# A change to a kernel

A Trainium2 kernel in Tile for eight cores. Each change is traced through the code before it is run; then its result is given, and at the end why.

## The inputs

From the reference program:

~~~python
kernel_name = 'mk_audio_tower_d1_tok_audfeat2048_r4_64c16b'
~~~

The reference program's inputs, by name, type and shape, before any split over the cores:

~~~text
x: bfloat16 [64, 96, 512]
L0_attn_Wq: bfloat16 [2048, 512]
L0_attn_Wk: bfloat16 [512, 512]
L0_attn_Wv: bfloat16 [512, 512]
L0_attn_Wo: bfloat16 [512, 2048]
L0_attn_qn_w: bfloat16 [128]
L0_attn_kn_w: bfloat16 [128]
L0_ffn_w1: bfloat16 [1408, 512]
L0_ffn_w2: bfloat16 [1408, 512]
L0_ffn_w3: bfloat16 [512, 1408]
~~~

## The kernel

This version passes the check below.

~~~python
import numpy as np
import concourse.tile as tile
from concourse import mybir
F32 = mybir.dt.float32
BF = mybir.dt.bfloat16
F16 = mybir.dt.float16
I32 = mybir.dt.int32
AF = mybir.ActivationFunctionType
OP = mybir.AluOpType
AX = mybir.AxisListType
GRP = [list(range(8))]
R8 = ("core_a", "core_b", "hbm")
def input_shard_spec():
    return {
        "x": (R8, None, None),
        "L0_attn_Wq": (R8, None),
        "L0_attn_Wk": (("core_a", "core_b"), "hbm"),
        "L0_attn_Wv": (R8, None),
        "L0_attn_Wo": (None, R8),
        "L0_ffn_w1": ("hbm", ("core_a", "core_b")),
        "L0_ffn_w2": ("hbm", ("core_a", "core_b")),
        "L0_ffn_w3": (R8, None),
    }
def _rope_tab():
    inv = 1.0 / 10000.0 ** (np.arange(0, 128, 2, dtype=np.float32) / 128)
    f = (np.arange(32, dtype=np.float32)[None, :] * inv[:, None]).astype(np.float32)
    c, s = np.cos(f), np.sin(f)
    m = np.zeros((128, 32, 2), np.float32)
    m[0:64, :, 0], m[0:64, :, 1] = c, s
    m[64:128, :, 0], m[64:128, :, 1] = -s, c
    return m
def kernel(tc, ins, outs):
    import ml_dtypes
    nc = tc.nc
    bf = ml_dtypes.bfloat16
    rope_d = nc.inline_tensor(_rope_tab().reshape(128, 64).astype(np.float16), name="ropec")
    ident_np = np.zeros((128, 256), np.float32)
    ident_np[:, 0:128] = np.eye(128)
    ident_np[:, 128:256] = 2 * np.eye(128)
    ident_d = nc.inline_tensor(ident_np.astype(bf), name="identc")
    mk = np.zeros((32, 640), np.float32)
    for t in range(32):
        mk[t, t:128:32] = 1.0
        for r in range(16):
            mk[t, 128 + 32 * r + t + 1 : 128 + 32 * r + 32] = -3.0e38
    mask_d = nc.inline_tensor(mk.astype(bf), name="maskc")
    bo = np.zeros((128, 4), np.float32)
    for b in range(4):
        bo[32 * b : 32 * b + 32, b] = 1.0
    bo_d = nc.inline_tensor(bo.astype(bf), name="blkones")
    x = ins["x"]
    out = outs[0]
    from contextlib import ExitStack
    with ExitStack() as es:
        cp = es.enter_context(tc.sbuf_pool(name="cp", bufs=1))
        wk = es.enter_context(tc.sbuf_pool(name="wk", bufs=2))
        psS = es.enter_context(tc.psum_pool(name="psS", bufs=2))
        psG = es.enter_context(tc.psum_pool(name="psG", bufs=2))
        def bigps(name, dt=F32, n=512):
            return psS.tile([128, 2, n], dt, name=name, tag="S")
        def psA(shape, name, dt=F32):
            return psG.tile(shape, dt, name=name, tag="GA")
        def psB(shape, name, dt=F32):
            return psG.tile(shape, dt, name=name, tag="GB")
        PS = (psA, psB)
        wu = cp.tile([128, 1], F32, name="wu")
        nc.vector.memset(wu[:], 0.0)
        wu2 = cp.tile([128, 1], F32, name="wu2")
        nc.scalar.activation(wu2[:], wu[:], AF.Exp)
        ident = cp.tile([128, 2, 128], BF, name="ident")
        mask = cp.tile([32, 640], BF, name="mask")
        bones = cp.tile([128, 4], BF, name="bones")
        rtab = cp.tile([128, 32, 2], F16, name="rtab")
        rdiag = cp.tile([128, 64], F16, name="rdiag")
        rope = cp.tile([128, 32, 2, 64], F16, name="rope")
        ropev = rope[:].rearrange("p t a f -> p t (a f)")
        ones = cp.tile([128, 128], BF, name="ones")
        nc.vector.memset(ones[:], 1.0)
        onesf = cp.tile([128, 128], F32, name="onesf")
        nc.vector.memset(onesf[:], 1.0)
        om = cp.tile([128, 128], BF, name="om")
        nc.vector.memset(om[:], 1.0 / 512)
        nhalf = cp.tile([128, 16], F32, name="nhalf")
        nc.vector.memset(nhalf[:], -0.5)
        vT = cp.tile([128, 4, 8, 33], BF, name="vT")
        nc.vector.memset(vT[:, :, :, 32:33], 1.0)
        pg = cp.tile([128, 4], F32, name="pg")
        nc.vector.memset(pg[:], 0.0)
        xt = cp.tile([128, 2, 3, 512], BF, name="xt")
        xq, xk, xv = xt[:, :, 0, :], xt[:, :, 1, :], xt[:, :, 2, :]
        wqn = cp.tile([128, 2, 512], BF, name="wqn", tag="wq")
        wkn = cp.tile([128, 256], BF, name="wkn")
        wvn = cp.tile([64, 512], BF, name="wvn")
        w12n = cp.tile([88, 2, 8, 128], BF, name="w12n")
        won = cp.tile([128, 4, 256], BF, name="won", tag="wo")
        nw = cp.tile([128, 2], BF, name="nw")
        def ldx(b, eng):
            g, i = divmod(b, 4)
            eng.dma_start(out=xt[32 * i : 32 * i + 32, g], in_=x[b].rearrange("(w c) t -> c w t", w=3))
        ldx(0, nc.sync)
        ldx(1, nc.scalar)
        for b in range(2, 8):
            ldx(b, nc.sync)
        nc.scalar.dma_start(out=wqn[:], in_=ins["L0_attn_Wq"].rearrange("(a p) f -> p a f", p=128))
        nc.scalar.dma_start(out=ident[:], in_=ident_d[:, :].rearrange("p (a f) -> p a f", a=2))
        nc.scalar.dma_start(out=wkn[:], in_=ins["L0_attn_Wk"][:, :])
        nc.scalar.dma_start(out=wvn[:], in_=ins["L0_attn_Wv"][:, :])
        nc.sync.dma_start(out=bones[:], in_=bo_d[:, :])
        nc.sync.dma_start(out=won[:], in_=ins["L0_attn_Wo"].rearrange("(a p) f -> p a f", p=128))
        nc.sync.dma_start(out=rtab[:], in_=rope_d[:, :].rearrange("p (t a) -> p t a", a=2))
        nc.sync.dma_start(out=nw[:, 0:1], in_=ins["L0_attn_qn_w"].rearrange("(p o) -> p o", o=1))
        nc.sync.dma_start(out=nw[:, 1:2], in_=ins["L0_attn_kn_w"].rearrange("(p o) -> p o", o=1))
        nc.sync.dma_start(out=mask[:], in_=mask_d[:, :])
        I = ident[:, 0, :]
        I2 = ident[:, 1, :]
        Ih = cp.tile([128, 128], F16, name="Ih")
        nw1 = cp.tile([128, 2], F32, name="nw1")
        mA = cp.tile([128, 1536], BF, name="mA", tag="mA")
        eA = cp.tile([128, 8, 1536], BF, name="eA")
        mG = cp.tile([128, 4], F32, name="mG")
        eG = cp.tile([128, 8, 4], F32, name="eG")
        mO = cp.tile([128, 2, 512], BF, name="mO")
        eO = cp.tile([128, 8, 2, 512], BF, name="eO")
        mF1 = cp.tile([128, 704], BF, name="mF1")
        eF = [cp.tile([128, 8, 704], BF, name=f"eF{w}") for w in range(2)]
        e3 = cp.tile([128, 8, 11, 64], BF, name="e3")
        my = [[cp.tile([128, 256], BF, name=f"my{g}{h}") for h in range(2)] for g in range(2)]
        ey = [[cp.tile([128, 8, 256], BF, name=f"ey{g}{h}") for h in range(2)] for g in range(2)]
        gam = cp.tile([128, 4], F32, name="gam")
        thr = cp.tile([128, 2, 4], F32, name="thr")
        cc = es.enter_context(
            tc.collective(
                replica_groups=GRP,
                shared_outs=[eA[:], eG[:], eO[:], eF[0][:], eF[1][:], e3[:], *[t[:] for r in ey for t in r]],
                sems=10,
            )
        )
        S = cc.sems
        def bcast(e, m, sem, pat):
            inc = cc.remote_dma_broadcast_einops(e[:], m[:], remote_sem=sem, repeat=pat)
            cc.wait_inc(sem, inc, acquire=[e[:]])
        SC = float(1.0 / np.sqrt(32.0))
        hT = [cp.tile([128, 4, 128], BF, name=f"hT{g}") for g in range(2)]
        y1 = [cp.tile([128, 4, 128], F16, name=f"y1{g}") for g in range(2)]
        vv = [cp.tile([128, 4, 128], F16, name=f"v{g}") for g in range(2)]
        uq = [cp.tile([128, 80, 32], BF, name="uqA"), None]
        sq = [cp.tile([128, 80, 32], BF, name="sqA"), None]
        h2 = [cp.tile([128, 4, 128], BF, name=f"h2{g}") for g in range(2)]
        y2 = [cp.tile([128, 4, 128], F16, name=f"y2{g}") for g in range(2)]
        def warm(n, ps=psA):
            pw = ps([128, 512], "pw") if ps is not None else bigps("pw")[:, 0, :]
            for _ in range(4 * n):
                nc.tensor.matmul(pw[:, 0:128], ones[:], ones[:, 0:128], start=True, stop=True)
        def q_prep():
            pt = psB([128, 4, 256], "ptq", BF)
            for d in range(4):
                for a in range(2):
                    nc.tensor.transpose(pt[:, d, a * 128 : (a + 1) * 128], wqn[:, a, d * 128 : (d + 1) * 128], I)
            nc.vector.tensor_copy(mA[:, 0:1024], pt[:].rearrange("p d f -> p (d f)"))
        def kv_prep():
            pt = psB([128, 512], "ptk", BF)
            for d in range(2):
                nc.tensor.transpose(pt[:, d * 128 : (d + 1) * 128], wkn[:, d * 128 : (d + 1) * 128], I)
            for d in range(4):
                nc.tensor.transpose(pt[:, 256 + d * 64 : 256 + (d + 1) * 64], wvn[:, d * 128 : (d + 1) * 128], I[0:64, 0:64])
            nc.vector.tensor_copy(mA[:, 1024:1536], pt[:])
            bcast(eA, mA, S[0], "R p f -> S p R f")
            w3n = cp.tile([64, 1408], BF, name="w3n", tag="wq")
            nc.vector.memset(w12n[0:1, 0, 0, 0:1], 0.0)
            nc.vector.memset(w12n[0:1, 1, 0, 0:1], 0.0)
            nc.vector.memset(w3n[0:1, 0:1], 0.0)
            nc.sync.dma_start(out=w12n[:, 0], in_=ins["L0_ffn_w1"].rearrange("(a p) f -> p a f", p=88))
            nc.sync.dma_start(out=w12n[:, 1], in_=ins["L0_ffn_w2"].rearrange("(a p) f -> p a f", p=88))
            nc.sync.dma_start(out=w3n[:], in_=ins["L0_ffn_w3"][:, :])
            return w3n
        def rope_build():
            nc.vector.tensor_tensor(rdiag[:], ident[:, 0, 0:64], ident[:, 0, 64:128], OP.add)
            for c in range(4):
                sl = slice(8 * c, 8 * c + 8)
                nc.gpsimd.tensor_tensor(
                    rope[:, sl],
                    rdiag[:].unsqueeze(1).unsqueeze(1).to_broadcast([128, 8, 2, 64]),
                    rtab[:, sl].unsqueeze(3).to_broadcast([128, 8, 2, 64]),
                    OP.mult,
                )
        def wo_prep():
            pt = psB([128, 2, 512], "pto", BF)
            for i in range(2):
                for a in range(4):
                    nc.tensor.transpose(pt[:, i, a * 128 : (a + 1) * 128], won[:, a, i * 128 : (i + 1) * 128], I)
            nc.vector.tensor_copy(mO[:], pt[:])
            bcast(eO, mO, S[2], "R p d f -> S p R d f")
        def vtrans(g):
            pt = psB([128, 4, 128], f"ptv{g}", BF)
            for sb in range(4):
                nc.tensor.transpose(pt[:, sb, :], xv[:, g, sb * 128 : (sb + 1) * 128], I)
            nc.vector.tensor_copy(vT[:, :, 4 * g : 4 * g + 4, 0:32], pt[:].rearrange("p s (b c) -> p s b c", b=4))
        mb = cp.tile([128, 2], BF, name="mb")
        fl = cp.tile([1, 1], I32, name="fl")
        def bound():
            sx = []
            for g in range(2):
                sx.append(wk.tile([128, 2, 512], BF, name="sx", tag="qt", bufs=2))
                nc.vector.tensor_tensor(sx[g][:], xt[:, g, 0:2, :], xt[:, g, 0:2, :], OP.mult)
                yield
            pn = psA([128, 2, 2, 16], "pn")
            for g in range(2):
                for w in range(2):
                    for tb in range(4):
                        nc.tensor.matmul(pn[:, w, g, 4 * tb : 4 * tb + 4], sx[g][:, w, tb * 128 : (tb + 1) * 128], bones[:], start=True, stop=True)
            nc.vector.tensor_reduce(mb[:], pn[:].rearrange("p w g f -> p w (g f)"), AX.X, OP.max)
            yield
            pm = psA([1, 2, 128], "pmb")
            for w in range(2):
                nc.tensor.matmul(pm[:, w, :], mb[:, w : w + 1], I, start=True, stop=True)
            m2 = cp.tile([1, 2], F32, name="m2")
            nc.vector.tensor_reduce(m2[:], pm[:], AX.X, OP.max)
            m3_ = cp.tile([1, 1], F32, name="m3_")
            nc.vector.tensor_tensor(m3_[:], m2[:, 0:1], m2[:, 1:2], OP.mult)
            nc.vector.tensor_scalar(fl[:], m3_[:], 50000.0, None, OP.is_le)
            yield
        pTs, pos = {}, {}
        def s_tile(n):
            pr, sb = divmod(n, 4)
            g, i0 = divmod(2 * pr, 4)
            if sb == 0:
                pTs[pr] = wk.tile([128, 4, 2, 512], BF, name="pT")
            p = bigps("s2")
            for j in range(2):
                sl = slice(32 * (i0 + j), 32 * (i0 + j) + 32)
                nc.tensor.matmul(p[:, j, :], xk[sl, g, sb * 128 : (sb + 1) * 128], xq[sl, g, :], start=True, stop=True)
            nc.scalar.activation(pTs[pr][:, sb], p[:], AF.Exp, scale=SC)
        def pv(n):
            pr, sb = divmod(n, 4)
            g, i0 = divmod(2 * pr, 4)
            if sb == 0:
                pos[pr] = psB([128, 2, 4, 33], "po")
            po, pT = pos[pr], pTs[pr]
            for j in range(2):
                for tb in range(4):
                    first = sb == 0 and j == 0 and tb == 0
                    nc.tensor.matmul(po[:, j, tb, :], pT[:, sb, j, tb * 128 : (tb + 1) * 128], vT[:, sb, 2 * pr + j, :], start=first, stop=(sb == 3), skip_group_check=True)
            if sb == 3:
                rc = wk.tile([128, 2, 4, 1], F32, name="rc")
                nc.vector.reciprocal(rc[:], po[:, :, :, 32:33])
                for j in range(2):
                    i = i0 + j
                    nc.vector.tensor_tensor(hT[g][:, :, 32 * i : 32 * i + 32], po[:, j, :, 0:32], rc[:, j].to_broadcast([128, 4, 32]), OP.mult)
        def tok_slow(b, big=False):
            g, i = divmod(b, 4)
            qs, ks = xq[32 * i : 32 * i + 32, g, :], xk[32 * i : 32 * i + 32, g, :]
            mx = wk.tile([128, 4], F32, name="mx", bufs=1)
            for tb in range(4):
                p = bigps("s1")[:, 0, :] if big else psA([128, 512], "s1")[:]
                nc.tensor.matmul(p, qs[:, tb * 128 : (tb + 1) * 128], ks, start=True, stop=True)
                nc.vector.tensor_reduce(mx[:, tb : tb + 1], p, AX.X, OP.max, negate=True)
            dg = wk.tile([128, 4, 128], BF, name="dg", bufs=1)
            for tb in range(4):
                nc.vector.tensor_scalar(dg[:, tb, :], I, mx[:, tb : tb + 1], None, OP.mult)
            pT = wk.tile([128, 4, 512], BF, name="pTs", tag="ctx", bufs=1)
            for sb in range(4):
                p = bigps("s3")[:, 0, :] if big else psA([128, 512], "s3")[:]
                nc.tensor.matmul(p, ks[:, sb * 128 : (sb + 1) * 128], qs, start=True, stop=False)
                nc.tensor.matmul(p, ones[:], dg[:].rearrange("p a f -> p (a f)"), start=False, stop=True)
                nc.scalar.activation(pT[:, sb, :], p, AF.Exp, scale=SC)
            po = bigps("pos")[:, 0, 0:132].rearrange("p (a f) -> p a f", a=4) if big else psB([128, 4, 33], "pos")[:]
            for tb in range(4):
                for sb in range(4):
                    nc.tensor.matmul(po[:, tb, :], pT[:, sb, tb * 128 : (tb + 1) * 128], vT[:, sb, b, :], start=(sb == 0), stop=(sb == 3))
            rc = wk.tile([128, 4, 1], F32, name="rcs", bufs=1)
            nc.vector.reciprocal(rc[:], po[:, :, 32:33])
            nc.vector.tensor_tensor(hT[g][:, :, 32 * i : 32 * i + 32], po[:, :, 0:32], rc[:].to_broadcast([128, 4, 32]), OP.mult)
        def layernorm(g, src, y):
            ps = PS[g]
            pm = ps([128, 128], "pm")
            for d in range(4):
                nc.tensor.matmul(pm[:], om[:], src[:, d, :], start=(d == 0), stop=(d == 3))
            yield
            xc = wk.tile([128, 4, 128], BF, name="xc")
            nc.vector.tensor_tensor(xc[:], src[:], pm[:].unsqueeze(1).to_broadcast([128, 4, 128]), OP.subtract)
            yield
            s2 = wk.tile([128, 4, 128], BF, name="s2q")
            nc.vector.tensor_tensor(s2[:], xc[:], xc[:], OP.mult)
            yield
            pv_ = ps([128, 1], "pv")
            for d in range(4):
                nc.tensor.matmul(pv_[:], s2[:, d, :], om[:, 0:1], start=(d == 0), stop=(d == 3))
            yield
            va = wk.tile([128, 1], F32, name="va")
            nc.vector.tensor_scalar(va[:], pv_[:], 1e-5, None, OP.add)
            rs = wk.tile([128, 1], F32, name="rs")
            nc.gpsimd.tensor_tensor(rs[:], va[:], nhalf[:, 0:1], OP.pow)
            yield
            dg = wk.tile([128, 128], BF, name="dgl")
            nc.vector.tensor_scalar(dg[:], I, rs[:], None, OP.mult)
            yield
            pb = ps([128, 128], "pbl")
            nc.tensor.matmul(pb[:], ones[:], dg[:], start=True, stop=True)
            yield
            nc.vector.tensor_tensor(y[:], xc[:], pb[:].unsqueeze(1).to_broadcast([128, 4, 128]), OP.mult)
            yield
        krs, rqs = {}, {}
        def qkv(g):
            ps = PS[g]
            y = y1[g]
            if g == 1:
                uq[1] = wk.tile([128, 80, 32], BF, name="uqB", tag="pT")
                sq[1] = wk.tile([128, 80, 32], BF, name="sqB", tag="pT")
            u, s2 = uq[g], sq[g]
            st = {}
            def kchain(n):
                if n == 0:
                    pss = bigps("pssk")
                    for kg in range(4):
                        nc.tensor.matmul(pss[:, 1, kg : kg + 1], s2[:, 64 + 4 * kg : 68 + 4 * kg, :], ones[:, 0:1], start=True, stop=True)
                    for t in range(32):
                        nc.tensor.matmul(pss[:, 0, t * 16 : t * 16 + 16], ropev[:, t, :], u[:, 64:80, t], start=True, stop=True)
                    yield
                    ss = wk.tile([128, 4], F32, name="ssk")
                    nc.vector.tensor_scalar(ss[:], pss[:, 1, 0:4], 1.0 / 128, 1e-6, OP.mult, OP.add)
                    rk = wk.tile([128, 4], F32, name="rk")
                    nc.gpsimd.tensor_tensor(rk[:], ss[:], nhalf[:, 0:4], OP.pow)
                    yield
                    st["kr0"] = wk.tile([128, 16, 32], F16, name="kr0", bufs=1)
                    nc.scalar.copy(st["kr0"][:], pss[:, 0, :].rearrange("p (t h) -> p h t", h=16))
                    st["rk"] = rk
                    yield
                elif n == 1:
                    dk = wk.tile([128, 4, 128], F16, name="dk", bufs=1)
                    for kg in range(4):
                        nc.vector.tensor_scalar(dk[:, kg, :], I, st["rk"][:, kg : kg + 1], None, OP.mult)
                    st["dk"] = dk
                    yield
                else:
                    prk = bigps("prk")
                    nc.tensor.matmul(prk[:, 0, :], ones[:], st["dk"][:].rearrange("p a f -> p (a f)"), start=True, stop=True)
                    yield
                    kr = wk.tile([128, 16, 32], F16, name="kr")
                    nc.vector.tensor_tensor(kr[:].rearrange("p h t -> p (h t)"), st["kr0"][:].rearrange("p h t -> p (h t)"), prk[:, 0, :], OP.mult)
                    krs[g] = kr
                    yield
            for n, hb in enumerate([4, 0, 1, 2, 3]):
                p = ps([128, 4, 128], "pq")
                for j in range(4):
                    for d in range(4):
                        if hb < 4:
                            hd = 4 * hb + j
                            w = eA[:, hd // 2, d * 256 + (hd % 2) * 128 : d * 256 + (hd % 2) * 128 + 128]
                        else:
                            w = eA[:, 2 * j + d // 2, 1024 + (d % 2) * 128 : 1152 + (d % 2) * 128]
                        nc.tensor.matmul(p[:, j, :], w, y[:, d, :], start=(d == 0), stop=(d == 3))
                    if j == 1:
                        yield
                yield
                c = 0 if hb < 4 else 1
                src = p[:].rearrange("p h (b t) -> p h b t", b=4)
                pat = "p (b h) t -> p h b t" if hb < 4 else "p (h b) t -> p h b t"
                sl = slice(16 * hb, 16 * hb + 16)
                if g == 1 and n % 2 == 1:
                    nc.scalar.activation(u[:, sl, :].rearrange(pat, b=4), src, AF.Copy, scale=nw1[:, c : c + 1])
                else:
                    nc.vector.tensor_scalar(u[:, sl, :].rearrange(pat, b=4), src, nw1[:, c : c + 1], None, OP.mult)
                yield
                nc.scalar.activation(s2[:, sl, :].rearrange(pat, b=4), src, AF.Square)
                yield
                if 1 <= n <= 3:
                    yield from kchain(n - 1)
            pvv = ps([128, 512], "pvv")
            for d in range(4):
                nc.tensor.matmul(pvv[:], y[:, d, :], eA[:, :, 1280 + d * 64 : 1344 + d * 64], start=(d == 0), stop=(d == 3))
            yield
            nc.scalar.copy(vv[g][:].rearrange("p g d -> p (g d)"), pvv[:])
            yield
        def attn(g):
            ps = PS[g]
            u, s2, v = uq[g], sq[g], vv[g]
            pss = ps([128, 16], "pss")
            for k in range(16):
                nc.tensor.matmul(pss[:, k : k + 1], s2[:, 4 * k : 4 * k + 4, :], ones[:, 0:1], start=True, stop=True)
            yield
            ss = wk.tile([128, 16], F32, name="ss")
            nc.vector.tensor_scalar(ss[:], pss[:], 128e-6, None, OP.add)
            rq = wk.tile([128, 16, 1], F32, name="rq")
            nc.gpsimd.tensor_tensor(rq[:].rearrange("p a o -> p (a o)"), ss[:], nhalf[:], OP.pow)
            yield
            qr = wk.tile([128, 64, 32], F16, name="qr")
            for tb in range(4):
                p = ps([128, 8, 64], "pqr")
                for t in range(8):
                    nc.tensor.matmul(p[:, t, :], ropev[:, tb * 8 + t, :], u[:, 0:64, tb * 8 + t], start=True, stop=True)
                yield
                if tb % 2:
                    nc.vector.tensor_copy(qr[:, :, tb * 8 : tb * 8 + 8], p[:].rearrange("p t h -> p h t"))
                else:
                    nc.scalar.copy(qr[:, :, tb * 8 : tb * 8 + 8], p[:].rearrange("p t h -> p h t"))
                yield
            kr = krs[g]
            psc = ps([128, 16, 32], "psc")
            nc.tensor.matmul(psc[:].rearrange("p a s -> p (a s)"), mask[:, 0:128], mask[:, 128:640], start=True, stop=False)
            for k in range(16):
                nc.tensor.matmul(psc[:, k, :], qr[:, 4 * k : 4 * k + 4, :], kr[:, k, :], start=False, stop=(k == 15))
            yield
            mx = wk.tile([128, 16, 1], F32, name="mxa")
            nc.vector.tensor_reduce(mx[:].rearrange("p a o -> p (a o)"), psc[:], AX.X, OP.max)
            yield
            sc = wk.tile([128, 16, 32], F32, name="sc", bufs=1)
            nc.vector.tensor_tensor(sc[:], psc[:], mx[:].to_broadcast([128, 16, 32]), OP.subtract)
            yield
            nc.vector.tensor_tensor(sc[:], sc[:], rq[:].to_broadcast([128, 16, 32]), OP.mult)
            yield
            ex = wk.tile([128, 16, 32], F16, name="ex")
            nc.scalar.activation(ex[:], sc[:], AF.Exp)
            yield
            sm = wk.tile([128, 16, 1], F32, name="sm")
            nc.vector.tensor_reduce(sm[:].rearrange("p a o -> p (a o)"), ex[:], AX.X, OP.add)
            yield
            rc = wk.tile([128, 16, 1], F32, name="rca")
            nc.vector.reciprocal(rc[:], sm[:])
            yield
            pb = wk.tile([128, 16, 32], F16, name="pb")
            nc.vector.tensor_tensor(pb[:], ex[:], rc[:].to_broadcast([128, 16, 32]), OP.mult)
            yield
            ppt = ps([128, 4, 128], "ppt", F16)
            pbv = pb[:].rearrange("p (g b) s -> p g (b s)", g=4)
            for gg in range(4):
                nc.tensor.transpose(ppt[:, gg, :], pbv[:, gg, :], Ih[:])
            yield
            pTa = wk.tile([128, 4, 128], F16, name="pTa")
            nc.vector.tensor_copy(pTa[:], ppt[:])
            yield
            if g == 0:
                ctx = wk.tile([128, 16, 4, 32], F16, name="ctx", bufs=1)
            else:
                ctx = wk.tile([128, 16, 4, 32], F16, name="ctx1", tag="pT")
            for b in range(4):
                pc = ps([128, 16, 32], "pc")
                sl = slice(32 * b, 32 * b + 32)
                for gg in range(4):
                    nc.tensor.matmul(pc[:, 4 * gg : 4 * gg + 4, :], v[sl, gg, :], pTa[sl, gg, :], start=True, stop=True)
                yield
                if b % 2 == 0:
                    nc.vector.tensor_copy(ctx[:, :, b, :], pc[:])
                else:
                    nc.scalar.copy(ctx[:, :, b, :], pc[:])
                yield
            po = ps([128, 4, 128], "pwo")
            cv = ctx[:].rearrange("p h b t -> p h (b t)")
            for D in range(4):
                for hd in range(16):
                    nc.tensor.matmul(po[:, D, :], eO[:, hd // 2, hd % 2, D * 128 : (D + 1) * 128], cv[:, hd, :], start=(hd == 0), stop=(hd == 15))
                yield
            nc.vector.tensor_tensor(h2[g][:], po[:], hT[g][:], OP.add)
            yield
        def ffn(g):
            hid = wk.tile([128, 12, 128], F16, name="hid")
            for ab in range(3):
                na = min(4, 11 - 4 * ab)
                p = bigps("pf")
                for w in range(2):
                    wv = eF[w][:].rearrange("p (d h) f -> p d (h f)", d=4)
                    for j in range(na):
                        a = 4 * ab + j
                        for d in range(4):
                            nc.tensor.matmul(p[:, w, j * 128 : (j + 1) * 128], wv[:, d, 128 * a : 128 * a + 128], y2[g][:, d, :], start=(d == 0), stop=(d == 3))
                    yield
                th = wk.tile([128, 512], F16, name="th", bufs=1)
                nc.scalar.activation(th[:, 0 : na * 128], p[:, 0, 0 : na * 128], AF.Tanh, scale=-0.5)
                yield
                nc.vector.scalar_tensor_tensor(hid[:, 4 * ab : 4 * ab + na].rearrange("p a f -> p (a f)"), th[:, 0 : na * 128], 1.0, p[:, 1, 0 : na * 128], OP.add, OP.mult)
                yield
            for h in range(2):
                p = PS[g]([128, 256], "py")
                for d in range(2):
                    nc.tensor.matmul(p[:, d * 128 : (d + 1) * 128], h2[g][:, 2 * h + d, :], I2, start=(d == 0), stop=False, skip_group_check=True)
                for a in range(11):
                    nc.tensor.matmul(p[:], hid[:, a, :], e3[:, 4 * h : 4 * h + 4, a, :], start=False, stop=(a == 10), skip_group_check=True)
                yield
                nc.scalar.mul(my[g][h][:], p[:], 0.5)
                yield
                bcast(ey[g][h], my[g][h], S[6 + 2 * g + h], "R p f -> S p R f")
                yield
                ov = out.rearrange("(r g b) t (h d) -> g h (b t) r d", r=8, g=2, h=2)[g, h]
                nc.sync.dma_start(out=ov, in_=ey[g][h][:])
                yield
        def gather_ffn():
            ab = wk.tile([88, 1024], BF, name="ab", tag="qt", bufs=2)
            nc.scalar.activation(ab[:], w12n[:, 0].rearrange("p a f -> p (a f)"), AF.Abs, accum_out=pg[0:88, 0:1])
            yield
            nc.vector.tensor_reduce(pg[0:88, 1:2], w12n[:, 1].rearrange("p a f -> p (a f)"), AX.X, OP.add, apply_absolute_value=True)
            yield
            nc.vector.tensor_reduce(pg[0:64, 2:3], w3n[:], AX.X, OP.add, apply_absolute_value=True)
            yield
            pgt = bigps("pgt")
            nc.tensor.matmul(pgt[:, 0, 0:4], onesf[:], pg[:], start=True, stop=True)
            yield
            nc.vector.tensor_copy(mG[:], pgt[:, 0, 0:4])
            yield
            bcast(eG, mG, S[1], "R p f -> S p R f")
            yield
            nc.vector.tensor_reduce(gam[:], eG[:].rearrange("p r f -> p f r"), AX.X, OP.add)
            n = 1.0 / (1408 * 512)
            nc.vector.tensor_scalar(thr[:, 0, :], gam[:], 0.5 * n, 0.5e-8, OP.mult, OP.add)
            nc.vector.tensor_scalar(thr[:, 1, :], gam[:], -0.5 * n, -0.5e-8, OP.mult, OP.add)
            yield
            for w in range(2):
                t = wk.tile([88, 8, 128], BF, name="qt", tag="qt", bufs=2)
                nc.vector.tensor_scalar(t[:], w12n[:, w], thr[0:88, 0, w : w + 1], None, OP.is_gt)
                yield
                nc.vector.tensor_scalar(w12n[:, w], w12n[:, w], thr[0:88, 1, w : w + 1], None, OP.is_lt)
                yield
                nc.vector.tensor_tensor(t[:], w12n[:, w], t[:], OP.subtract)
                yield
                pt = bigps(f"ptw{w}", BF, 352)
                ptv = pt[:].rearrange("p a f -> p (a f)")
                for a in range(8):
                    nc.tensor.transpose(ptv[:, a * 88 : (a + 1) * 88], t[:, a, :], I[0:88, 0:88])
                yield
                mF = mF1 if w else cp.tile([128, 704], BF, name="mF0", tag="mA")
                nc.vector.tensor_copy(mF[:], ptv)
                yield
                bcast(eF[w], mF, S[3 + w], "R p f -> S p R f")
                yield
            q3 = wk.tile([64, 1408], BF, name="q3", tag="qt", bufs=2)
            nc.vector.tensor_scalar(q3[:], w3n[:], thr[0:64, 0, 2:3], None, OP.is_gt)
            yield
            nc.vector.tensor_scalar(w3n[:], w3n[:], thr[0:64, 1, 2:3], None, OP.is_lt)
            yield
            nc.vector.tensor_tensor(q3[:], w3n[:], q3[:], OP.subtract)
            yield
            pt = bigps("ptw3", BF, 352)
            ptv = pt[:].rearrange("p a f -> p (a f)").rearrange("p (a f) -> p a f", f=64)
            for a in range(11):
                nc.tensor.transpose(ptv[:, a, :], q3[:, a * 128 : (a + 1) * 128], I[0:64, 0:64])
            yield
            m3 = cp.tile([128, 11, 64], BF, name="m3", tag="wo")
            nc.vector.tensor_copy(m3[:], ptv)
            yield
            bcast(e3, m3, S[5], "R p a f -> S p R a f")
            yield
        E = mybir.EngineType
        ms = ExitStack()
        ms.enter_context(tc.manual_schedule(engines={E.PE, E.Activation, E.DVE, E.Pool, E.SP}))
        B0 = bound()
        LN = [layernorm(g, hT[g], y1[g]) for g in range(2)]
        LM = [layernorm(g, h2[g], y2[g]) for g in range(2)]
        Q = [qkv(g) for g in range(2)]
        G = gather_ffn()
        st = {"b": B0, "l": LN[0], "L": LN[1], "m": LM[0], "M": LM[1], "q": Q[0], "Q": Q[1], "g": G}
        st["a"], st["A"], st["f"], st["F"] = attn(0), attn(1), ffn(0), ffn(1)
        def go(order):
            for c in order:
                if c != " ":
                    next(st[c], None)
        warm(6)
        s_tile(0)
        s_tile(1)
        warm(1)
        q_prep()
        s_tile(2)
        vtrans(0)
        s_tile(3)
        w3n = kv_prep()
        pv(0)
        go("b b")
        nc.vector.tensor_copy(Ih[:], I)
        nc.vector.tensor_scalar(nw1[:], nw[:], 1.0, None, OP.add)
        rope_build()
        s_tile(4)
        warm(1)
        pv(1)
        s_tile(5)
        warm(1)
        pv(2)
        go("b")
        warm(1)
        pv(3)
        s_tile(6)
        wo_prep()
        pv(4)
        s_tile(7)
        go("b")
        warm(1)
        pv(5)
        s_tile(8)
        vtrans(1)
        pv(6)
        s_tile(9)
        warm(2)
        pv(7)
        safe = nc.values_load(fl[0:1, 0:1], min_val=0, max_val=1)
        with tc.If(safe == 0):
            for b in range(4):
                tok_slow(b)
        s_tile(10)
        s_tile(11)
        warm(1)
        go("lll")
        pv(8)
        pv(9)
        s_tile(12)
        warm(2)
        pv(10)
        s_tile(13)
        go("ll")
        pv(11)
        s_tile(14)
        warm(1)
        go("lll")
        pv(12)
        s_tile(15)
        go("q")
        pv(13)
        go("q")
        pv(14)
        go("qq")
        pv(15)
        with tc.If(safe == 0):
            for b in range(4, 8):
                tok_slow(b, True)
        go("g")
        go(
            "qLgqLqqLqqqLqqgLqqqqgqLqqqLLgqqgqqqQQQQgaaagQgaQaaaQQQgQQaaaQQQaQQQQQaQQaQaQQqQQaAaAAAaaqg"
            "AAAAaAaggaQAaaagQaaAaAAaaagAaaAgAgAAAgAAaAAmAAgAmmgAAAmmggAAmgmAmggfAMMffMffMffMMffMMfFfFf"
            "FFfFfFfFFFFFFFfFFfffFFFFfF"
        )
        for c in st:
            for _ in st[c]:
                print("left", c)
        ms.close()
~~~

## The check

Each version is built for the chip and then run in the instruction-level simulator with its race detector on. The run must end, and the outputs must be finite and agree with the reference within bounds. A version can fail by a data race, a semaphore race, a deadlock, NaN or inf, wrong values, a read of memory that it has not written, or a refusal by the build. The simulator fills memory that was never written with NaN and refuses most reads of bytes that still belong to an earlier tile. Tile gives a tile its slot at its first write; tiles of one tag take their slots in the order in which the code first writes them, while other ready work may be reordered; a deadlock over slots is found when the kernel is built.

## Change 1, to the kernel above

~~~diff
--- before.py
+++ after.py
@@ -29,6 +29,7 @@
     m[0:64, :, 0], m[0:64, :, 1] = c, s
     m[64:128, :, 0], m[64:128, :, 1] = -s, c
     return m
+FL = {'u00': 'D', 'u01': 'A', 'u02': 'D', 'u03': 'A', 'u04': 'D', 'vv0': 'A', 'qr00': 'D', 'qr01': 'A', 'qr02': 'D', 'qr03': 'A', 'qr04': 'D', 'qr05': 'A', 'cx00': 'D', 'cx01': 'A', 'cx02': 'D', 'cx03': 'A', 'pt0': 'D', 'sc0': 'D', 'pb0': 'D', 'kr0': 'D', 'dk0': 'D', 'prk0': 'A', 'my00': 'A', 'my01': 'A', 'u10': 'D', 'u11': 'A', 'u12': 'D', 'u13': 'A', 'u14': 'D', 'vv1': 'A', 'qr10': 'D', 'qr11': 'A', 'qr12': 'D', 'qr13': 'A', 'qr14': 'D', 'qr15': 'A', 'cx10': 'D', 'cx11': 'A', 'cx12': 'D', 'cx13': 'A', 'pt1': 'D', 'sc1': 'D', 'pb1': 'D', 'kr1': 'D', 'dk1': 'D', 'prk1': 'A', 'my10': 'A', 'my11': 'A', 'qa0': 'P', 'qb0': 'P', 'mf0': 'D', 'qa1': 'P', 'qb1': 'P', 'mf1': 'D', 'qa2': 'P', 'qb2': 'P', 'mf2': 'D', 'ab1': 'A', 'ab2': 'A'}
 def kernel(tc, ins, outs):
     import ml_dtypes
     nc = tc.nc
@@ -270,6 +271,20 @@
             rc = wk.tile([128, 4, 1], F32, name="rcs", bufs=1)
             nc.vector.reciprocal(rc[:], po[:, :, 32:33])
             nc.vector.tensor_tensor(hT[g][:, :, 32 * i : 32 * i + 32], po[:, :, 0:32], rc[:].to_broadcast([128, 4, 32]), OP.mult)
+        def ev(key, o, i, scale=None):
+            print("EV", key, nc.get_next_instruction_name())
+            if FL[key] == "A":
+                if scale is None:
+                    nc.scalar.copy(o, i)
+                else:
+                    nc.scalar.activation(o, i, AF.Copy, scale=scale)
+            elif scale is None:
+                nc.vector.tensor_copy(o, i)
+            else:
+                nc.vector.tensor_scalar(o, i, scale, None, OP.mult)
+        def el(key):
+            print("EV", key, nc.get_next_instruction_name())
+            return nc.gpsimd if FL[key] == "P" else nc.vector
         def layernorm(g, src, y):
             ps = PS[g]
             pm = ps([128, 128], "pm")
@@ -312,23 +327,17 @@
                 if n == 0:
                     pss = bigps("pssk")
                     for kg in range(4):
-                        nc.tensor.matmul(pss[:, 1, kg : kg + 1], s2[:, 64 + 4 * kg : 68 + 4 * kg, :], ones[:, 0:1], start=True, stop=True)
-                    for t in range(32):
-                        nc.tensor.matmul(pss[:, 0, t * 16 : t * 16 + 16], ropev[:, t, :], u[:, 64:80, t], start=True, stop=True)
+                        nc.tensor.matmul(pss[:, 0, kg : kg + 1], s2[:, 64 + 4 * kg : 68 + 4 * kg, :], ones[:, 0:1], start=True, stop=True)
                     yield
                     ss = wk.tile([128, 4], F32, name="ssk")
-                    nc.vector.tensor_scalar(ss[:], pss[:, 1, 0:4], 1.0 / 128, 1e-6, OP.mult, OP.add)
+                    nc.vector.tensor_scalar(ss[:], pss[:, 0, 0:4], 1.0 / 128, 1e-6, OP.mult, OP.add)
                     rk = wk.tile([128, 4], F32, name="rk")
                     nc.gpsimd.tensor_tensor(rk[:], ss[:], nhalf[:, 0:4], OP.pow)
-                    yield
-                    st["kr0"] = wk.tile([128, 16, 32], F16, name="kr0", bufs=1)
-                    nc.scalar.copy(st["kr0"][:], pss[:, 0, :].rearrange("p (t h) -> p h t", h=16))
                     st["rk"] = rk
                     yield
                 elif n == 1:
                     dk = wk.tile([128, 4, 128], F16, name="dk", bufs=1)
-                    for kg in range(4):
-                        nc.vector.tensor_scalar(dk[:, kg, :], I, st["rk"][:, kg : kg + 1], None, OP.mult)
+                    el(f"dk{g}").tensor_tensor(dk[:], I.unsqueeze(1).to_broadcast([128, 4, 128]), st["rk"][:].unsqueeze(2).to_broadcast([128, 4, 128]), OP.mult)
                     st["dk"] = dk
                     yield
                 else:
@@ -336,7 +345,7 @@
                     nc.tensor.matmul(prk[:, 0, :], ones[:], st["dk"][:].rearrange("p a f -> p (a f)"), start=True, stop=True)
                     yield
                     kr = wk.tile([128, 16, 32], F16, name="kr")
-                    nc.vector.tensor_tensor(kr[:].rearrange("p h t -> p (h t)"), st["kr0"][:].rearrange("p h t -> p (h t)"), prk[:, 0, :], OP.mult)
+                    ev(f"prk{g}", kr[:].rearrange("p h t -> p (h t)"), prk[:, 0, :])
                     krs[g] = kr
                     yield
             for n, hb in enumerate([4, 0, 1, 2, 3]):
@@ -356,10 +365,7 @@
                 src = p[:].rearrange("p h (b t) -> p h b t", b=4)
                 pat = "p (b h) t -> p h b t" if hb < 4 else "p (h b) t -> p h b t"
                 sl = slice(16 * hb, 16 * hb + 16)
-                if g == 1 and n % 2 == 1:
-                    nc.scalar.activation(u[:, sl, :].rearrange(pat, b=4), src, AF.Copy, scale=nw1[:, c : c + 1])
-                else:
-                    nc.vector.tensor_scalar(u[:, sl, :].rearrange(pat, b=4), src, nw1[:, c : c + 1], None, OP.mult)
+                ev(f"u{g}{n}", u[:, sl, :].rearrange(pat, b=4), src, nw1[:, c : c + 1])
                 yield
                 nc.scalar.activation(s2[:, sl, :].rearrange(pat, b=4), src, AF.Square)
                 yield
@@ -369,7 +375,7 @@
             for d in range(4):
                 nc.tensor.matmul(pvv[:], y[:, d, :], eA[:, :, 1280 + d * 64 : 1344 + d * 64], start=(d == 0), stop=(d == 3))
             yield
-            nc.scalar.copy(vv[g][:].rearrange("p g d -> p (g d)"), pvv[:])
+            ev(f"vv{g}", vv[g][:].rearrange("p g d -> p (g d)"), pvv[:])
             yield
         def attn(g):
             ps = PS[g]
@@ -383,18 +389,19 @@
             rq = wk.tile([128, 16, 1], F32, name="rq")
             nc.gpsimd.tensor_tensor(rq[:].rearrange("p a o -> p (a o)"), ss[:], nhalf[:], OP.pow)
             yield
-            qr = wk.tile([128, 64, 32], F16, name="qr")
-            for tb in range(4):
-                p = ps([128, 8, 64], "pqr")
-                for t in range(8):
-                    nc.tensor.matmul(p[:, t, :], ropev[:, tb * 8 + t, :], u[:, 0:64, tb * 8 + t], start=True, stop=True)
-                yield
-                if tb % 2:
-                    nc.vector.tensor_copy(qr[:, :, tb * 8 : tb * 8 + 8], p[:].rearrange("p t h -> p h t"))
-                else:
-                    nc.scalar.copy(qr[:, :, tb * 8 : tb * 8 + 8], p[:].rearrange("p t h -> p h t"))
+            qr = wk.tile([128, 80, 32], F16, name="qr")
+            t0 = 0
+            for n, w in enumerate([6, 6, 5, 5, 5, 5]):
+                p = ps([128, 6, 80], "pqr")
+                for t in range(w):
+                    nc.tensor.matmul(p[:, t, :], ropev[:, t0 + t, :], u[:, :, t0 + t], start=True, stop=True)
+                yield
+                ev(f"qr{g}{n}", qr[:, :, t0 : t0 + w], p[:, 0:w, :].rearrange("p t h -> p h t"))
+                t0 += w
                 yield
             kr = krs[g]
+            el(f"kr{g}").tensor_tensor(kr[:], kr[:], qr[:, 64:80, :], OP.mult)
+            yield
             psc = ps([128, 16, 32], "psc")
             nc.tensor.matmul(psc[:].rearrange("p a s -> p (a s)"), mask[:, 0:128], mask[:, 128:640], start=True, stop=False)
             for k in range(16):
@@ -406,7 +413,7 @@
             sc = wk.tile([128, 16, 32], F32, name="sc", bufs=1)
             nc.vector.tensor_tensor(sc[:], psc[:], mx[:].to_broadcast([128, 16, 32]), OP.subtract)
             yield
-            nc.vector.tensor_tensor(sc[:], sc[:], rq[:].to_broadcast([128, 16, 32]), OP.mult)
+            el(f"sc{g}").tensor_tensor(sc[:], sc[:], rq[:].to_broadcast([128, 16, 32]), OP.mult)
             yield
             ex = wk.tile([128, 16, 32], F16, name="ex")
             nc.scalar.activation(ex[:], sc[:], AF.Exp)
@@ -418,7 +425,7 @@
             nc.vector.reciprocal(rc[:], sm[:])
             yield
             pb = wk.tile([128, 16, 32], F16, name="pb")
-            nc.vector.tensor_tensor(pb[:], ex[:], rc[:].to_broadcast([128, 16, 32]), OP.mult)
+            el(f"pb{g}").tensor_tensor(pb[:], ex[:], rc[:].to_broadcast([128, 16, 32]), OP.mult)
             yield
             ppt = ps([128, 4, 128], "ppt", F16)
             pbv = pb[:].rearrange("p (g b) s -> p g (b s)", g=4)
@@ -426,7 +433,7 @@
                 nc.tensor.transpose(ppt[:, gg, :], pbv[:, gg, :], Ih[:])
             yield
             pTa = wk.tile([128, 4, 128], F16, name="pTa")
-            nc.vector.tensor_copy(pTa[:], ppt[:])
+            ev(f"pt{g}", pTa[:], ppt[:])
             yield
             if g == 0:
                 ctx = wk.tile([128, 16, 4, 32], F16, name="ctx", bufs=1)
@@ -438,10 +445,7 @@
                 for gg in range(4):
                     nc.tensor.matmul(pc[:, 4 * gg : 4 * gg + 4, :], v[sl, gg, :], pTa[sl, gg, :], start=True, stop=True)
                 yield
-                if b % 2 == 0:
-                    nc.vector.tensor_copy(ctx[:, :, b, :], pc[:])
-                else:
-                    nc.scalar.copy(ctx[:, :, b, :], pc[:])
+                ev(f"cx{g}{b}", ctx[:, :, b, :], pc[:])
                 yield
             po = ps([128, 4, 128], "pwo")
             cv = ctx[:].rearrange("p h b t -> p h (b t)")
@@ -475,7 +479,7 @@
                 for a in range(11):
                     nc.tensor.matmul(p[:], hid[:, a, :], e3[:, 4 * h : 4 * h + 4, a, :], start=False, stop=(a == 10), skip_group_check=True)
                 yield
-                nc.scalar.mul(my[g][h][:], p[:], 0.5)
+                ev(f"my{g}{h}", my[g][h][:], p[:], 0.5)
                 yield
                 bcast(ey[g][h], my[g][h], S[6 + 2 * g + h], "R p f -> S p R f")
                 yield
@@ -486,10 +490,15 @@
             ab = wk.tile([88, 1024], BF, name="ab", tag="qt", bufs=2)
             nc.scalar.activation(ab[:], w12n[:, 0].rearrange("p a f -> p (a f)"), AF.Abs, accum_out=pg[0:88, 0:1])
             yield
-            nc.vector.tensor_reduce(pg[0:88, 1:2], w12n[:, 1].rearrange("p a f -> p (a f)"), AX.X, OP.add, apply_absolute_value=True)
-            yield
-            nc.vector.tensor_reduce(pg[0:64, 2:3], w3n[:], AX.X, OP.add, apply_absolute_value=True)
-            yield
+            for w, src in ((1, w12n[:, 1].rearrange("p a f -> p (a f)")), (2, w3n[:])):
+                n = src.shape[0]
+                print("EV", f"ab{w}", nc.get_next_instruction_name())
+                if FL[f"ab{w}"] == "A":
+                    ab = wk.tile([n, src.shape[1]], BF, name="ab", tag="qt", bufs=2)
+                    nc.scalar.activation(ab[:], src, AF.Abs, accum_out=pg[0:n, w : w + 1])
+                else:
+                    nc.vector.tensor_reduce(pg[0:n, w : w + 1], src, AX.X, OP.add, apply_absolute_value=True)
+                yield
             pgt = bigps("pgt")
             nc.tensor.matmul(pgt[:, 0, 0:4], onesf[:], pg[:], start=True, stop=True)
             yield
@@ -504,11 +513,9 @@
             yield
             for w in range(2):
                 t = wk.tile([88, 8, 128], BF, name="qt", tag="qt", bufs=2)
-                nc.vector.tensor_scalar(t[:], w12n[:, w], thr[0:88, 0, w : w + 1], None, OP.is_gt)
-                yield
-                nc.vector.tensor_scalar(w12n[:, w], w12n[:, w], thr[0:88, 1, w : w + 1], None, OP.is_lt)
-                yield
-                nc.vector.tensor_tensor(t[:], w12n[:, w], t[:], OP.subtract)
+                el(f"qa{w}").tensor_scalar(t[:], w12n[:, w], thr[0:88, 0, w : w + 1], None, OP.is_gt)
+                yield
+                el(f"qb{w}").scalar_tensor_tensor(t[:], w12n[:, w], thr[0:88, 1, w : w + 1], t[:], OP.is_lt, OP.subtract)
                 yield
                 pt = bigps(f"ptw{w}", BF, 352)
                 ptv = pt[:].rearrange("p a f -> p (a f)")
@@ -516,16 +523,14 @@
                     nc.tensor.transpose(ptv[:, a * 88 : (a + 1) * 88], t[:, a, :], I[0:88, 0:88])
                 yield
                 mF = mF1 if w else cp.tile([128, 704], BF, name="mF0", tag="mA")
-                nc.vector.tensor_copy(mF[:], ptv)
+                ev(f"mf{w}", mF[:], ptv)
                 yield
                 bcast(eF[w], mF, S[3 + w], "R p f -> S p R f")
                 yield
             q3 = wk.tile([64, 1408], BF, name="q3", tag="qt", bufs=2)
-            nc.vector.tensor_scalar(q3[:], w3n[:], thr[0:64, 0, 2:3], None, OP.is_gt)
-            yield
-            nc.vector.tensor_scalar(w3n[:], w3n[:], thr[0:64, 1, 2:3], None, OP.is_lt)
-            yield
-            nc.vector.tensor_tensor(q3[:], w3n[:], q3[:], OP.subtract)
+            el("qa2").tensor_scalar(q3[:], w3n[:], thr[0:64, 0, 2:3], None, OP.is_gt)
+            yield
+            el("qb2").scalar_tensor_tensor(q3[:], w3n[:], thr[0:64, 1, 2:3], q3[:], OP.is_lt, OP.subtract)
             yield
             pt = bigps("ptw3", BF, 352)
             ptv = pt[:].rearrange("p a f -> p (a f)").rearrange("p (a f) -> p a f", f=64)
@@ -533,7 +538,7 @@
                 nc.tensor.transpose(ptv[:, a, :], q3[:, a * 128 : (a + 1) * 128], I[0:64, 0:64])
             yield
             m3 = cp.tile([128, 11, 64], BF, name="m3", tag="wo")
-            nc.vector.tensor_copy(m3[:], ptv)
+            ev("mf2", m3[:], ptv)
             yield
             bcast(e3, m3, S[5], "R p a f -> S p R a f")
             yield
@@ -547,6 +552,24 @@
         G = gather_ffn()
         st = {"b": B0, "l": LN[0], "L": LN[1], "m": LM[0], "M": LM[1], "q": Q[0], "Q": Q[1], "g": G}
         st["a"], st["A"], st["f"], st["F"] = attn(0), attn(1), ffn(0), ffn(1)
+        def tok_s():
+            for n in range(10, 16):
+                s_tile(n)
+                yield
+        def tok_p():
+            for n in range(8, 16):
+                pv(n)
+                yield
+        def tok_i():
+            with tc.If(safe == 0):
+                for b in range(4, 8):
+                    tok_slow(b, True)
+            yield
+        def filler():
+            while True:
+                warm(1, None)
+                yield
+        st["s"], st["p"], st["i"], st["w"] = tok_s(), tok_p(), tok_i(), filler()
         def go(order):
             for c in order:
                 if c != " ":
@@ -591,39 +614,19 @@
         with tc.If(safe == 0):
             for b in range(4):
                 tok_slow(b)
-        s_tile(10)
-        s_tile(11)
-        warm(1)
-        go("lll")
-        pv(8)
-        pv(9)
-        s_tile(12)
-        warm(2)
-        pv(10)
-        s_tile(13)
-        go("ll")
-        pv(11)
-        s_tile(14)
-        warm(1)
-        go("lll")
-        pv(12)
-        s_tile(15)
-        go("q")
-        pv(13)
-        go("q")
-        pv(14)
-        go("qq")
-        pv(15)
-        with tc.If(safe == 0):
-            for b in range(4, 8):
-                tok_slow(b, True)
-        go("g")
-        go(
-            "qLgqLqqLqqqLqqgLqqqqgqLqqqLLgqqgqqqQQQQgaaagQgaQaaaQQQgQQaaaQQQaQQQQQaQQaQaQQqQQaAaAAAaaqg"
-            "AAAAaAaggaQAaaagQaaAaAAaaagAaaAgAgAAAgAAaAAmAAgAmmgAAAmmggAAmgmAmggfAMMffMffMffMMffMMfFfFf"
-            "FFfFfFfFFFFFFFfFFfffFFFFfF"
-        )
-        for c in st:
-            for _ in st[c]:
-                print("left", c)
+        def step(c):
+            n0 = nc.get_next_instruction_name()
+            try:
+                next(st[c])
+            except StopIteration:
+                return False
+            print("STEP", c, n0)
+            return True
+        print("POSTSTART", nc.get_next_instruction_name())
+        for c in "ssppspspspsppp":
+            step(c)
+        for c in "liwwwwgqLaQmAfMF":
+            while step(c):
+                if c in "wi":
+                    break
         ms.close()
~~~

### Trace

1. The hunks in order.
- `FL` is a module dictionary that maps a site key to an engine letter.
- `ev` and `el` are helpers that print a name and pick ACT, DVE or Pool.
- `kchain`: the K rope matmuls and tile `kr0` go; `ss` reads `pss[:, 0, 0:4]`; `dk` is one broadcast `tensor_tensor`; `kr` now holds only `prk`.
- `qkv`: the `u`, `vv` evacuations go through `ev`.
- `attn`: `qr` grows from 64 to 80 (head, batch) rows, in six PSUM tiles `[128, 6, 80]` of tags GA/GB; a new in-place multiply is made on `kr`; `sc`, `pb`, `pTa`, `ctx` go through the helpers.
- `ffn`: `my` goes through `ev` with scale 0.5.
- `gather_ffn`: the two abs sums go to ACT with scratch in tag `qt`; the ternary steps become `tensor_scalar` plus `scalar_tensor_tensor` on Pool.
- New generators `tok_s`, `tok_p`, `tok_i`, `filler`; the tail order becomes `"ssppspspspsppp"` and then `"liwwwwgqLaQmAfMF"`.

2. Keys. Is any key missing? `u{g}{n}` needs n 0..4 and `qr{g}{n}` needs n 0..5, for both g; `cx`, `my`, `vv`, `pt`, `sc`, `pb`, `kr`, `dk`, `prk`, `qa/qb/mf` 0..2 and `ab1`, `ab2` are also needed. All are in `FL`. `kr0` appears once as a key and its old tile is gone, so nothing collides.

3. K rope by hand. `w` runs over 6, 6, 5, 5, 5, 5, with `t0` = 0, 6, 12, 17, 22, 27, and ends at 32, the token count. First trip: six matmuls write `p[:, 0..5, :]`, and `ev` copies `qr[:, :, 0:6]`. Third trip: `t0`=12, five rows are written and `p[:, 0:w, :]` reads five. Last trip: 27..31. Every column of `qr` is written and no unwritten PSUM row is read. A tile takes 6*80*4 = 1920 bytes, below the 2048-byte bank.

4. `start=True` falls on each of those matmuls in one bank. Does a later start damage an earlier row? The Trainium skill's PSUM page says that `first_mm` clears bits, not data, over the bank. Each row is a single matmul with nothing to accumulate, so the data stands. The same holds for the four columns of `pssk`, now in bank half 0.

5. Does `u[:, :, t]` have rows 64:80 written? `hb`=4 comes first in `[4, 0, 1, 2, 3]` and writes `sl` = 64:80. The order runs `q` to its end before `a`, and `Q` before `A`. Closed.

6. Is the algebra of K unchanged? `s2[:, 64+4*kg : 68+4*kg, :]` as stationary gives 128 rows (head, token). `dk` places `rk[row, kg]` on diagonals, and the ones matmul spreads it, so `prk[:, 0, :]` is indexed (kg, head, token), which is `p h t` over 16 by 32. `qr[:, 64:80, :]` is indexed the same way. The product is the old `kr0 * prk`, with one more F16 rounding for the factor. `rk` is an inverse RMS, so F16 range is not stressed by any printed constant.

7. The broadcast `dk`: `I.unsqueeze(1)` is [128, 1, 128] widened to [128, 4, 128], and `rk` [128, 4, 1] is widened likewise; element (p, kg, f) = I[p, f]*rk[p, kg], as before. Both SBUF inputs of this and of the `kr` multiply start at partition 0, so the VectorE quadrant hazard does not arise. `kr` is in place with identical patterns; output and first input do not overlap partially.

8. Pool operands. `t`, `w12n`, `w3n`, `thr`, `q3` are all SBUF, so the ban on PSUM for GpSimd is not met. `scalar_tensor_tensor(t, w, thr1, t, is_lt, subtract)` gives (w < thr1) - (w > thr0), the old result. Does the second Pool instruction read partitions of another core? Both cover 0:88 (or 0:64) of the same tile, so each core reads its own writes. Whether Pool accepts this opcode is not shown; the Trainium skill does not say, so some refusal risk remains.

9. `w12n` and `w3n` were overwritten in place before and now stay intact. Later readers are only the `qb` lines, which want the raw weights. Good.

10. Abs sums: `accum_out=pg[0:n, w : w + 1]` with n = 88 then 64. `pg` is memset to zero whole, so rows 88:128 and column 3 are defined for the `onesf` matmul. Output scratch is BF while the accumulator is F32, matching the column-0 form. The name `n` is reassigned to `1.0 / (1408 * 512)` only after the loop. Closed.

11. Tag `qt`, two slots: sx, sx, ab, ab, ab, t, t, q3. Each `ab` is written once and never read; each `t` is consumed by transposes before the next-but-one. No third live tile exists.

12. Tag `pT`, two slots: pTs[0], [1], [2], [3], uqB, sqB, ctx1. `s12` starts pTs[3], which replaces pTs[1], finished by `pv(7)`. uqB and sqB start in `Q`, after `pv(15)`. ctx1 is first written after the `pss` matmuls and the six `qr` groups of `A`, the last readers of sqB and uqB; the removed kchain reader makes this no later. Closed.

13. The token string gives s10, s11, pv8, pv9, s12, pv10, s13, pv11, s14, pv12, s15, pv13, pv14, pv15: six s and eight p, each pv after its s. `safe` is bound before `tok_i` first runs. `i` precedes `L`, so the slow rewrite of `hT[1]` is ahead of its LayerNorm; `l` reads `hT[0]`, whose slow path stands earlier.

14. Can the serial order leave work undone? `while step(c)` ends on StopIteration for all but `w` and `i`. `tok_i` does its body before its one yield. Each of g, q, L, a, Q, m, A, f, M, F is drained. Dependencies: q needs y1[0] from l; a needs kr and eO; f needs y2[0] from m and eF, e3 from g; all stand earlier. PSUM tags hold at most one pending tile per generator, with no other generator in between, so no slot cycle forms.

15. Collectives: order eA, eO, eG, eF0, eF1, e3, ey00, ey01, ey10, ey11, with S[0], S[2], S[1], S[3..9]; each semaphore has one use, and the order is the same on all cores. mF0 reuses mA's slot after the eA and eG waits. No shared increment.

16. Filler: `warm(1, None)` takes a `bigps` tile and writes 128 columns that nobody reads. It runs four times between i and g, on two slots, all on PE. No reader or bank conflict.

17. SBUF space, bytes per partition at 32-byte rounding. `cp`: through xt 19712; wq to nw 10528 (30240); Ih to mA 3360 (33600); eA, eG, mG, mO, eO 43168 (76768); mF1, eF, e3 35200 (111968); my, ey 18432 (130400); gam, thr, hT to y2, mb and scalars 20672 (151072). `wk`: qt 5632, pT 16384, tok_slow and rc 5248, layernorm 4736, kchain 3200, `qr` 2*5120 = 10240, other attn tiles 8832, hid and th 7168: 61440. The total is 212512 against about 212,800, so about 300 bytes remain. The change adds 2048 for `qr` and frees 1024 of `kr0`. It fits on the printed tiles, tightly; any unseen reservation above about 300 bytes would refuse the build.

18. Weighing. No ordering, slot or value fault was found. The riskiest new access is the in-place `kr` multiply by `qr[:, 64:80, :]`, closed by the six `ev` copies covering tokens 0..31. The remaining doubts are build ones: the narrow space margin first, then the Pool opcode. The forecast is a pass.

Verdict before the run: it passes the check (chance of passing: 77 in 100).

### Result

The version was refused by the build.

~~~text
ValueError: I-1114: Engine Pool is invalid for TensorScalarPtr instruction. Must be DVE. A scalar_tensor_tensor runs only on the Vector engine (DVE), and the compiler refuses the program. Use nc.vector.scalar_tensor_tensor
~~~

## Trying a fix

The message refuses a scalar_tensor_tensor on engine Pool and names DVE as the only engine for it. Step 8 left this opcode as a doubt. The change turned the compare and subtract of the ternary steps into el(f"qb{w}").scalar_tensor_tensor and el("qb2").scalar_tensor_tensor. FL gives qb0, qb1 and qb2 the letter 'P', so el returns nc.gpsimd at all three uses. The build stops at one; the other two would likely be refused the same way. Both printed lines must therefore issue on nc.vector. The fused form and its operands can stay. The qa lines are tensor_scalar, which the message's sentence does not name, so they stay on Pool. The fourth scalar_tensor_tensor line, in ffn, already uses nc.vector.

~~~diff
--- before.py
+++ after.py
@@ -516,5 +516,5 @@
                 el(f"qa{w}").tensor_scalar(t[:], w12n[:, w], thr[0:88, 0, w : w + 1], None, OP.is_gt)
                 yield
-                el(f"qb{w}").scalar_tensor_tensor(t[:], w12n[:, w], thr[0:88, 1, w : w + 1], t[:], OP.is_lt, OP.subtract)
+                nc.vector.scalar_tensor_tensor(t[:], w12n[:, w], thr[0:88, 1, w : w + 1], t[:], OP.is_lt, OP.subtract)
                 yield
                 pt = bigps(f"ptw{w}", BF, 352)
@@ -531,5 +531,5 @@
             el("qa2").tensor_scalar(q3[:], w3n[:], thr[0:64, 0, 2:3], None, OP.is_gt)
             yield
-            el("qb2").scalar_tensor_tensor(q3[:], w3n[:], thr[0:64, 1, 2:3], q3[:], OP.is_lt, OP.subtract)
+            nc.vector.scalar_tensor_tensor(q3[:], w3n[:], thr[0:64, 1, 2:3], q3[:], OP.is_lt, OP.subtract)
             yield
             pt = bigps("ptw3", BF, 352)
~~~

No scalar_tensor_tensor is left on Pool. The values stay (w < thr1) - (w > thr0), all operands are in SBUF from partition 0, and Tile orders the Pool write of t or q3 before the DVE read. No tile is added. What could still show is a refusal of the Pool tensor_scalar with its pointer scalar, or the narrow space margin from step 17. Both look less likely than a pass. Chance of passing: 82 in 100.

The patched version passed the check.

The run confirms that the build accepts the Pool `tensor_scalar` lines and the tile space; the patched version was not run on a chip. The patch cures the fault and adds no wait by hand. It gives up Pool for the three fused steps, and leaves `qb0` to `qb2` in `FL` unused. Setting those keys to `'D'` would mend it too. "The fourth scalar_tensor_tensor line" miscounts: three such lines are in the code, and the one in `ffn` is the third.

## Why change 1 failed

The rule is the build's own, as the message states it: a `scalar_tensor_tensor` may be issued only on the Vector engine. Before the change, the ternary steps were two `tensor_scalar` and one `tensor_tensor`, all on `nc.vector`, so neither the opcode nor the engine could offend. No shape, wait or value plays a part.

On a chip. The build refuses this version, so no program exists and nothing reaches a chip.

The trace in hindsight. Step 8 raised the doubt and left it as "some refusal risk"; step 18 then ranked it below the space margin. The opcode's engine was not checked against the kernel's own uses of it. The starting kernel issues `tensor_tensor` on `nc.gpsimd` in `rope_build` and `layernorm`, but its only `scalar_tensor_tensor`, in `ffn`, is on `nc.vector`. The new pairing had no precedent and deserved the first rank. Lack of a precedent is a doubt and not a proof: `tensor_scalar` on Pool had none either, and the patched version builds with it.

The doubt that step 18 drew from the space total of step 17 was unfounded, since the patched version allocates the same tiles and builds.

Step 6 mislabels an index: the pattern "p (h b) t -> p h b t" puts KV head `kg` at rows 64 + 4*kg to 67 + 4*kg, one row for each batch. So the 128 rows of `s2[:, 64+4*kg : 68+4*kg, :]` are (batch, token) and not (head, token), and `prk[:, 0, :]` is indexed (kg, batch, token). Its conclusion stands, because `qr[:, 64:80, :]` has the same order.

Step 15 is wrong to place `mF0` after the eA wait. `cc.wait_inc`, as used here, only declares that a count will come and holds no engine; accesses to the acquired buffer wait, and `eA` is first read in `q`, which follows `g`. Of the two waits, only the one for `eG` stands ahead of the copy into `mF0`, through `gam` and `thr`.

To carry over. When a change moves or fuses an operation onto Pool through an engine selector, resolve each key to its engine and check the opcode there: `scalar_tensor_tensor` is accepted only on the Vector engine.
